# Gated long convolution with residual, then layer norm and routed experts

A Trainium2 kernel in raw Bass, and a series of changes to it. Each change is traced through the code, then its result is given.

The kernel keeps all sixteen batches in `x_sb` and treats them as four groups of four; each group has eight units of two heads, so `CONV` is 32, and Pool, DVE, ACT and PE step through a common range of slots. Pool, DVE and ACT build the `kv` planes from `ct`, PE convolves them with `toep` into PSUM, products go into `terms`, and PE transposes and sums these for the residual. A second norm, the router logits, a shared feed-forward in blocks 0 to 7 and eight experts in blocks 8 to 15 follow, the parts before the experts overlapped with the convolution of later groups. Every engine runs its own instruction stream, and semaphores that count uses in the order of `TP`, `FU` and `norms` order them.

## The inputs

The reference program's inputs, by name, type and shape:

~~~text
x: float32 [16, 128, 256]
ctx_2048: float32 [16, 128, 256]
g_xattn: float32 [1]
g_ffn: float32 [1]
L0_xattn_ssm_kernel: float32 [16, 256]
L0_xattn_D: float32 [16]
L0_ffn_Wg: float32 [256, 8]
L0_ffn_W1: float32 [8, 256, 352]
L0_ffn_W3: float32 [8, 256, 352]
L0_ffn_W2: float32 [8, 352, 256]
L0_ffn_sw1: float32 [256, 352]
L0_ffn_sw3: float32 [256, 352]
L0_ffn_sw2: float32 [352, 256]
~~~

## The kernel

This version passes the check below. Parts that the changes do not touch are left out, as marked.

~~~python
from contextlib import ExitStack
import concourse.bass as bass
from concourse import mybir
F32 = mybir.dt.float32
F32R = mybir.dt.float32r
I32 = mybir.dt.int32
ALU = mybir.AluOpType
ACT = mybir.ActivationFunctionType
AX_X = mybir.AxisListType.X
P = 128
B, CH, L = 16, 128, 256
DH = 8
H = CH // DH
BLK = L // P
NG = 4
GB = B // NG
PL = BLK * GB
NPL = 36
KVH = NPL * PL
QPL = 12
CW = QPL * PL
E, HID, CAP = 8, 352, B * CH // 8
KPAD = L + P - 1
HC = (0, 128, HID - 128)
AGAIN = 2 * 128 - HC[2]
GUW, DW = 2 * 2 * HID, 3 * L
ROW = L + 2
HP = 3 * 128
SHW = 2 * 2 * HP
EPS = 1e-5
UNITS = H // 2
ROUNDED = (4, 5, 6, 7, 8, 10, 12, 14)
DOWN_SPLITS = [("shared", 4)] + [("expert", blk) for blk in ROUNDED if blk >= 8]
CONV = NG * UNITS
THREE_BANKS = 15
XRING, BRING = 4, 4
OUT_OF_RANGE = 4096.0
SPLIT_HIGH, SPLIT_SLOT = 9, 10
SETS = 5
SGS = 3
ROUTER_SLOT = 6
KVQ = 4 * KVH
KVRING = 5
REST_SLOT = 21
TERMS = 8
TURNS = 22
FULL_TERMS = 2
HEADS = 24
TROW = HEADS * 64
EXPERT_SPLIT_SLOT = CONV + 12
DOWN_SLOTS = {CONV + 5: 4, EXPERT_SPLIT_SLOT + 1: 8}
DOWN_LOW_SLOTS = {CONV + 5: 4, EXPERT_SPLIT_SLOT + 2: 8}
STEPS = {
    "ln1_stats": 1, "ln1_scale": 2, "ln1_apply": 2, "turn_q": 5,
    "turn_r0": 1, "turn_r1": 2, "residual0": 2, "residual1": 3, "ln2_stats": 3, "ln2_scale": 4, "ln2_apply": 5,
    "turn_xT": 6, "tokens_low": 7, "logits": 10, "exp": 10, "places": 12, "gate": 12, "scatter": 12,
}
FIRST_STEPS = {"ln2_stats": 3, "ln2_scale": 3, "ln2_apply": 4, "turn_xT": 7, "tokens_low": 8}
THIRD_STEPS = {"ln2_apply": 4, "logits": 9, "exp": 9, "places": 10, "gate": 10, "scatter": 10}
OWN_STEPS = (FIRST_STEPS, {}, THIRD_STEPS)
LAST_STEPS = {
    "turn_r0": 1, "turn_r1": 1, "residual0": 2, "residual1": 2, "ln2_stats": 2, "ln2_scale": 2, "ln2_apply": 2,
    "turn_xT": 4, "tokens_low": 5, "logits": 7, "exp": 7, "gate": 8, "places": 9, "scatter": 9,
}
SCATTER_REST = {24: 0, CONV: 1}
POOL_SUMS = [("ln1", g) for g in range(1, NG)]
PREPARING = ("ln1_stats", "ln1_scale", "ln1_apply", "turn_q")
def due(step, s):
    if step in PREPARING:
        g, late = divmod(s - STEPS[step], UNITS)
        return g + 1 if late == 0 and 0 < g + 1 < NG else -1
    if s == CONV + LAST_STEPS[step]:
        return NG - 1
    for g, own in enumerate(OWN_STEPS):
        if s == UNITS * (g + 1) + own.get(step, STEPS[step]):
            return g
    return -1
def kv_due(s):
    g, i = divmod(s, UNITS)
    return (g + 1, i // 2) if i % 2 == 0 and g + 1 < NG else (-1, 0)
def unit(s):
    g, i = divmod(s, UNITS)
    return g, (i + 4 * (g % 2)) % UNITS
def z_place(s):
    return s % 3 if s < THREE_BANKS else (s - THREE_BANKS) % 2
def z_before(s):
    return max((k for k in range(s) if z_place(k) == z_place(s)), default=-1)
def quarter(g, i):
    return (i + 2 * (g % 2)) % 4
def first_head(g, u):
    return 2 * u + 8 * (g % 2)
def terms_of(g):
    return TERMS if g < FULL_TERMS else TERMS // 2
def shared_uses():
    first = {8 * g + 16 + i - (g == 2): ("gu", 2 * g + i, 2) for g in range(NG - 1) for i in range(2)}
    rest = []
    for g in range(2):
        m, n = 2 * g, 2 * g + 1
        rest += [("gu", m, 0), ("gu", m, 1), ("gu", n, 0), ("y", m, 0), ("gu", n, 1), ("y", n, 0)]
    rest[-3:] = [("gu", 3, 1), ("y", 2, 0)]
    rest += [("gu", 4, 0), ("y", 3, 0), ("gu", 6, 2), ("gu", 7, 2), ("gu", 4, 1), ("gu", 5, 0), ("gu", 5, 1), ("y", 4, 0),
             ("gu", 6, 0), ("gu", 6, 1), ("y", 5, 0), ("gu", 7, 0), ("gu", 7, 1), ("y", 6, 0), ("y", 7, 0)]
    at, s = {}, min(first)
    while rest or s <= max(first):
        if s in first:
            at[s] = first[s]
        elif s >= REST_SLOT:
            at[s] = rest.pop(0)
        s += 1
    return at
SHARED_AT = shared_uses()
SLOTS = max(SHARED_AT) + 1
XE_SLOT = SLOTS - 2
# ... lines 114 to 121 left out
FU = [SHARED_AT[s] for s in sorted(SHARED_AT)]
SHARED_USES = len(FU)
WIDE_USES = sum(s < CONV + 2 for s in SHARED_AT)
FU += expert_uses()
FU_AT = {use: n for n, use in enumerate(FU)}
GU_SEQ = [use for use in FU if use[0] == "gu"]
GU_NUM = {use: n for n, use in enumerate(GU_SEQ)}
SPLIT_SEQ = [use for use in GU_SEQ if use[1] in ROUNDED]
SPLIT_NUM = {use: n for n, use in enumerate(SPLIT_SEQ)}
def use_ahead(n):
    k = max((m for m in range(n) if FU[m][0] == "gu"), default=-1)
    return FU[k] if k >= 0 and FU[k] in SPLIT_NUM and all(FU[m][0] != "gu" for m in range(k + 1, n)) and n == k + 1 else None
def down_number(blk):
    return 0 if blk < 8 else DOWN_SPLITS.index(("expert", blk))
def gu_last(blk):
    return max(FU_AT[("gu", blk, c)] for c in range(3))
# ... lines 138 to 146 left out
TP = transposing_uses()
TP_AT = {use: n for n, use in enumerate(TP)}
BY_ACT = {"q": True, "xT": False, "xe": False, "r": False, "logits": False, "pos": False}
def build(nc, x, ctxt, kpad, skip_d, g_x, g_f, wg, w1, w3, w2, sw1, sw3, sw2, out):
    xd = nc.dram_tensor("xd_scratch", (E * CAP, ROW), F32, kind="Internal").ap()
    kskip = nc.dram_tensor("kskip_scratch", (H, KPAD), F32, kind="Internal").ap()
    out_rows = out.rearrange("b c l -> (b c) l")
    with ExitStack() as ctx:
        def sb(name, shape, dt=F32):
            return ctx.enter_context(nc.sbuf_tensor(name, shape, dt))
        def sem(name):
            return ctx.enter_context(nc.semaphore(name))
        x_sb = sb("x_sb", [P, B, L])
        with ExitStack() as convolving:
            ct = convolving.enter_context(nc.sbuf_tensor("ct", [P, 2, H * CW], F32))
            toep = convolving.enter_context(nc.sbuf_tensor("toep", [P, H, L], F32))
# ... lines 163 to 175 left out
        with ExitStack() as early:
            qr = early.enter_context(nc.sbuf_tensor("qr", [P, 2, H * QPL * PL], F32))
# ... lines 178 to 236 left out
        z = [ctx.enter_context(nc.psum_tensor(f"z{i}", [P, 2, 512], F32)) for i in range(2)]
        fbz = ctx.enter_context(nc.psum_tensor("fbz", [P, 2, 512], F32))
        fb = [fbz[:, i, :] for i in range(2)]
        z_banks = [*z, fbz]
        tp = [ctx.enter_context(nc.psum_tensor(f"tp{i}", [P, 512], F32)) for i in range(2)]
# ... lines 242 to 254 left out
        small_in = sem("small_in")
        gates_in = sem("gates_in")
        gates_copied = sem("gates_copied")
        shared_gu_in = sem("shared_gu_in")
        shared_down_in = sem("shared_down_in")
        gu_in = [sem(f"gu_in{i}") for i in range(SETS)]
        down_in = [sem(f"down_in{i}") for i in range(SETS)]
        router_placed = sem("router_placed")
        lg_copied = sem("lg_copied")
        w_high = sem("w_high")
        w_low_dve = sem("w_low_dve")
        w_low_pool = sem("w_low_pool")
        xd_zeroed = sem("xd_zeroed")
        pool_consts = sem("pool_consts")
        dve_consts = sem("dve_consts")
        tanh_done = sem("tanh_done")
        skip_added = sem("skip_added")
        skip_stored = sem("skip_stored")
        kv_pool = sem("kv_pool")
        kv_dve = sem("kv_dve")
        kv_square = sem("kv_square")
        stats_done = sem("stats_done")
        rstd_done = sem("rstd_done")
        xn_done = sem("xn_done")
        xrow_done = sem("xrow_done")
        xrow_dve = sem("xrow_dve")
        q_done = sem("q_done")
        z_ready = sem("z_ready")
        prods = sem("prods")
        folded = sem("folded")
        expert_memory = sem("expert_memory")
        tp_ready = sem("tp_ready")
        tp_free_act = sem("tp_free_act")
        tp_free_dve = sem("tp_free_dve")
        f_ready = sem("f_ready")
        silu_done = sem("silu_done")
        x_high = sem("x_high")
        f_free = sem("f_free")
        hidden_high = sem("hidden_high")
        hidden_low = sem("hidden_low")
# ... lines 295 to 309 left out
        stored = [sem(f"stored{i}") for i in range(2)]
        def view(t, off, dims, parts=P):
            a = t[:]
            row = a.ap[0][0]
            return bass.AP(a.tensor, a.offset + off, [[row, parts], *dims])
        def tp_wait(eng, n):
            if n >= 2:
                by_act = BY_ACT[TP[n - 2][0]]
                count = sum(BY_ACT[TP[k][0]] == by_act for k in range(n - 1))
                eng.wait_ge(tp_free_act if by_act else tp_free_dve, count)
        def f_bank(n):
            if n < WIDE_USES:
                return fb[n % 2][:, :], n - 2
            m = n - WIDE_USES + WIDE_USES % 2
            k = m % 6
            bank = fb[k][:, :] if k < 2 else z[(k - 2) // 2][:, k % 2, :]
            if m < 2:
                return bank, n - 2
            return bank, (n - 6 if m >= 6 else None)
        def last_bank(t):
            return f_bank(len(FU) - 1 + t)[0]
        def plain(ap):
            return ap.bitcast(F32)
        def turned_high(eng, n):
            eng.wait_ge(x_high, sum(use[0] in ("xT", "xe") for use in TP[:n + 1]))
        def rows(blk, c):
            return HID - 256 if blk >= 8 and c == 2 else P
        def hidden(blk, c):
            return hL[:, blk % 4, :] if c == 2 else hT[:, blk % 2, c, :]
        def hidden_free(eng, blk, c):
            before = blk - (4 if c == 2 else 2)
            if before in ROUNDED:
                eng.wait_ge(hidden_low, SPLIT_NUM[("gu", before, c)] + 1)
            elif before >= 0:
                eng.wait_ge(f_ready, FU_AT[("y", before, 0)] + 1)
        def rounded_hidden(blk, c, low):
            return hid_tail[:, blk % 4, low, :] if c == 2 else hid_head[:, blk % 2, c, low, :]
        def rounded_down(blk, low, first=0, n=DW):
            return down_parts[:, down_number(blk) % 2, low, first:first + n]
        def raw_down(blk):
            return shared_down[:, :] if blk < 8 else down_set[(blk - 8) % SETS]
        def halves_ready(eng, blk):
            eng.wait_ge(hidden_low, 1 + max(SPLIT_NUM[("gu", blk, c)] for c in range(3)))
        norms = [("ln1", 0)]
        for s in range(SLOTS):
            norms += [(what, due(what + "_stats", s)) for what in ("ln1", "ln2") if due(what + "_stats", s) >= 0]
        NORM_AT = {what: n for n, what in enumerate(norms)}
        def norm_read(eng, n):
            what, g = norms[n]
            eng.wait_ge(xn_done if what == "ln1" else xrow_done, g + 1)
            if n == 0:
                eng.wait_ge(xn_dve, 1)
        def load_rows(sp, e):
# ... lines 363 to 365 left out
            if e >= XRING:
                sp.wait_ge(tp_ready, TP_AT[("xe", e - XRING, 0)] + 1)
                sp.wait_ge(tok_done, e - XRING + 1)
                sp.wait_ge(f_free, FU_AT[("y", 8 + e - XRING, 0)] + 1)
            sp.dma_start(xe[:, e % XRING, :, :],
                         xd[e * CAP:(e + 1) * CAP, :].rearrange("(t p) n -> p t n", p=P)).then_inc(xe_in[e % XRING], 16)
        def kv_planes(g, i, o, a, dims_kv, dims_ct):
            return (view(kv, (4 * g + i) % KVRING * KVQ + o, [[KVH, 4], *dims_kv]),
                    view(ct, (g % 2) * H * CW + 4 * quarter(g, i) * CW + a, [[CW, 4], *dims_ct]))
        def kv_products(eng, g, i, first, done):
            n = 4 - first
            dst, left = kv_planes(g, i, 64 * first, 0, [[64, n], [1, 64]], [[0, n], [1, 64]])
            _, right = kv_planes(g, i, 0, PL * first, [], [[PL, n], [1, 64]])
            eng.tensor_tensor(dst, left, right, ALU.mult)
            dst, left = kv_planes(g, i, 256, 0, [[1, 32]], [[1, 32]])
            _, right = kv_planes(g, i, 0, 32, [], [[1, 32]])
            eng.tensor_tensor(dst, left, right, ALU.mult).then_inc(done, 1)
        def kv_place_free(eng, g, i):
            eng.wait_ge(ctx_in[g], 16)
            if 4 * g + i >= KVRING:
                eng.wait_ge(z_ready, 2 * (4 * g + i - KVRING) + 2)
# ... lines 387 to 390 left out
            def mul(row, col, zo, qo, td, zd, qd):
                return eng.tensor_tensor(view(terms, t0 + row * TROW + col, [[64, 2], *td]),
                                         view(src, zo, [[512, 2], *zd]),
                                         view(qr, q0 + qo, [[CW, 2], *qd]), ALU.mult)
# ... lines 395 to 402 left out
        def _(sp):
            def load_ctx(g):
                if g >= 2:
                    sp.wait_ge(kv_pool, 4 * (g - 2) + 3)
                    sp.wait_ge(kv_square, 4 * (g - 2) + 3)
                    if g == 2:
                        sp.wait_ge(kv_dve, 1)
                sp.dma_start(ct[:, g % 2, :], ctxt[g]).then_inc(ctx_in[g], 16)
# ... lines 411 to 417 left out
            def load_toeplitz(k):
                h, n = (4 * k, 4) if k else (2, 2)
                src = bass.AP(kskip.tensor, kskip.offset + h * KPAD, [[1, P], [KPAD, n], [1, L]])
                sp.dma_start(toep[:, h:h + n, :], src).then_inc(toep_in[k], 16)
            def load_gu(dst, a1, a3, done):
                for m, a in ((0, a1), (1, a3)):
                    sp.dma_start(dst[:, m * 2 * HID:(m + 1) * 2 * HID].rearrange("p (k n) -> p k n", k=2),
                                 a.rearrange("(k p) n -> p k n", p=P)).then_inc(done, 16)
            def load_shared_gu():
                raw = shared_gu[:, :].rearrange("p (m k n) -> p m k n", m=2, k=2)
                for m, a in ((0, sw1), (1, sw3)):
                    w = a.rearrange("(k p) n -> p k n", p=P)
                    sp.dma_start(raw[:, m, :, 0:2 * P], w[:, :, 0:2 * P]).then_inc(shared_gu_in, 16)
                    sp.dma_start(raw[:, m, :, 2 * P + AGAIN:HP], w[:, :, 2 * P:HID]).then_inc(shared_gu_in, 16)
            def load_tail(dst, a2, done, first):
                sp.dma_start(dst[:, 0:2 * L].rearrange("p (k n) -> p k n", k=2),
                             a2[0:256, :].rearrange("(k p) n -> p k n", p=P)).then_inc(done, 16)
                sp.dma_start(dst[first:first + HID - 256, 2 * L:3 * L], a2[256:HID, :]).then_inc(done, 16)
            def load_expert(e):
                if e == 0:
                    sp.wait_ge(tp_ready, TP_AT[("r", NG - 1, 1)] + 1)
                if e >= SETS:
                    sp.wait_ge(w_low_dve, e - SETS + 2)
                    sp.wait_ge(f_ready, FU_AT[("y", 8 + e - SETS, 0)] + 1)
                load_gu(gu_set[e % SETS], w1[e], w3[e], gu_in[e % SETS])
                load_tail(down_set[e % SETS], w2[e], down_in[e % SETS], 0)
# ... lines 444 to 467 left out
            for n in range(8):
                if n == 2:
                    for e in range(SETS):
                        load_expert(e)
                sp.wait_ge(f_free, FU_AT[("y", n, 0)] + 1)
                sp.dma_start(out[2 * n:2 * n + 2].rearrange("b c l -> c b l"),
                             x_sb[:, 2 * n:2 * n + 2, :]).then_inc(base_stored, 16)
# ... lines 475 to 484 left out
        def _(pool):
            linked = [0]
            def chain(ins):
                linked[0] += 1
                ins.then_inc(plink, 1)
                pool.wait_ge(plink, linked[0])
            def scale_and_bias(n):
                pool.wait_ge(stats_done, n + 1)
                if n >= 1:
                    norm_read(pool, n - 1)
                if norms[n] in POOL_SUMS:
                    chain(pool.tensor_scalar(veps[:, :], mv[:, :, 1], EPS, None, ALU.add))
                    pool.tensor_scalar(mneg[:, :], mv[:, :, 0], -1.0, None, ALU.mult)
                chain(pool.tensor_tensor(rstd[:, :], veps[:, :], mhalf[:, :], ALU.pow))
                pool.tensor_tensor(nbias[:, :], mneg[:, :], rstd[:, :], ALU.mult).then_inc(rstd_done, 1)
# ... lines 500 to 503 left out
            pool.affine_select(out=anti[:, :], in_=anti[:, :], compare_op=ALU.not_equal, fill=1.0, base=1 - P,
                               pattern=[[1, P]], channel_multiplier=1).then_inc(pool_consts, 1)
            chain(pool.memset(rstd[:, :], 1.0))
            chain(pool.tensor_tensor(rstd[:, :], rstd[:, :], rstd[:, :], ALU.pow))
            pool.wait_ge(dve_consts, 5)
            scale_and_bias(0)
            kv_place_free(pool, 0, 1)
            for c in range(1, 4):
                kv_products(pool, 0, c, 1, kv_pool)
            scale_and_bias(1)
            pool.affine_select(out=tri[:, :], in_=ones[:, :], compare_op=ALU.is_ge, fill=0.0, base=-1,
                               pattern=[[1, P]], channel_multiplier=-1).then_inc(pool_consts, 1)
            pool.iota(ebase[:, :, :], pattern=[[0, GB], [CAP, E]], base=0, channel_multiplier=0,
                      allow_small_or_imprecise_dtypes=True).then_inc(pool_consts, 1)
            pool.iota(prio[:, :, :], pattern=[[0, GB], [-1, E]], base=E, channel_multiplier=0,
                      allow_small_or_imprecise_dtypes=True).then_inc(pool_consts, 1)
            def fold(s):
                g, u = unit(s)
                pool.wait_ge(prods, s + 1)
                low, high = (view(terms, first_head(g, u) * 64 + i * 4 * TROW, [[TROW, 4], [1, 128]])
                             for i in range(2))
                pool.tensor_tensor(low, low, high, ALU.add).then_inc(folded, 1)
            def scatter(g, parts):
                for b in parts:
                    n = GB * g + b
                    pool.indirect_dma_start(
                        out=xd, out_offset=bass.IndirectOffsetOnAxis(ap=dest[:, n:n + 1], axis=0),
                        in_=xrow[:, g % 2, b, :], in_offset=None, bounds_check=E * CAP - 1,
                        oob_is_err=False).then_inc(scattered[g % 2], 16)
            def split_up():
                pool.wait_ge(w_high, 1)
                up = slice(2 * HP, 4 * HP)
                pool.tensor_tensor(wl_gu[0][:, up], shared_gu[:, up], plain(wh_gu[0][:, up]),
                                   ALU.subtract).then_inc(w_low_pool, 1)
            for s in range(SLOTS):
                g, i = kv_due(s)
                if g >= 0:
                    kv_place_free(pool, g, i)
                    kv_products(pool, g, i, 1, kv_pool)
                if 1 <= s <= CONV and unit(s - 1)[0] >= FULL_TERMS:
                    fold(s - 1)
                for what in ("ln1", "ln2"):
                    if due(what + "_scale", s) >= 0 and (what, due(what + "_scale", s)) != ("ln1", 1):
                        scale_and_bias(NORM_AT[(what, due(what + "_scale", s))])
                if s == SLOTS - 1:
                    pool.wait_ge(z_ready, CONV)
                    pool.memset(bg[:, :, :, :], 0.0).then_inc(pool_consts, 1)
                g = due("scatter", s)
                if s in SCATTER_REST:
# ... lines 553 to 566 left out
            def gather(e):
# ... lines 568 to 571 left out
                if e >= BRING:
                    pool.wait_ge(f_free, FU_AT[("y", 8 + e - BRING, 0)] + 1)
                for t in range(2):
                    pool.indirect_dma_start(
# ... lines 576 to 579 left out
            for e in range(E):
                if e + 1 < E:
                    gather(e + 1)
                for t in range(2):
                    pool.wait_ge(f_free, FU_AT[("y", 8 + e, 0)] + 1 + (t if e == E - 1 else 0))
                    pool.indirect_dma_start(
                        out=out_rows, out_offset=bass.IndirectOffsetOnAxis(ap=tok[:, e, t:t + 1], axis=0),
# ... lines 587 to 589 left out
        def _(act):
# ... lines 591 to 598 left out
            def norm1(g):
                def free():
                    if g >= 1:
                        act.wait_ge(tp_ready, TP_AT[("q", g - 1, 1)] + 1)
                normalise(NORM_AT[("ln1", g)], lambda b: xn[:, b, :], free)
            def norm2(g):
                def free():
                    if g == 1:
                        act.wait_ge(xd_zeroed, 16 * 4)
                    if g >= 2:
                        act.wait_ge(scattered[g % 2], 16 * GB)
                normalise(NORM_AT[("ln2", g)], lambda b: xrow[:, g % 2, b, 0:L], free)
            def squares(g, i):
                kv_place_free(act, g, i)
                dst, src = kv_planes(g, i, 0, 0, [[1, 64]], [[1, 64]])
                act.activation(dst, src, ACT.Square).then_inc(kv_square, 1)
            def q_copy(g):
                o = (g % 2) * H * QPL * PL
                if g >= 2:
                    act.wait_ge(prods, UNITS * (g - 1))
                for k in range(BLK):
                    n = TP_AT[("q", g, k)]
# ... lines 621 to 625 left out
                act.activation(view(qr, o + DH * PL, [[QPL * PL, H], [1, 4 * PL]]),
                               view(qr, o, [[QPL * PL, H], [1, 4 * PL]]), ACT.Copy).then_inc(q_done, 1)
            def xT_high(g):
                if g >= 2:
                    act.wait_ge(f_ready, gu_last(2 * (g - 2) + 1) + 1)
                for k in range(2):
                    n = TP_AT[("xT", g, k)]
                    act.wait_ge(tp_ready, n + 1)
                    act.activation(xTh[:, g % 2, k, :], tp[n % 2][:, :], ACT.Copy).then_inc(x_high, 1)
            def exponentials(g):
                act.wait_ge(shifted, g + 1)
                if g >= 1:
                    act.wait_ge(gate_done, g)
                act.activation(ex[:, :, :], sh[:, :, :], ACT.Exp).then_inc(exp_done, 1)
            def silu(n):
                kind, blk, c = FU[n]
                if kind != "gu":
                    return
                k = GU_NUM[FU[n]]
                act.wait_ge(f_ready, n + 1)
                if k >= SGS:
                    act.wait_ge(f_free, FU_AT[GU_SEQ[k - SGS]] + 1)
                bank, _ = f_bank(n)
                if blk < 8 and c == 2:
                    if blk >= 2:
                        act.wait_ge(tp_ready, TP_AT[("logits", blk // 2 - 1, 0)] + 1)
                    act.activation(lgT[:, blk % 2 * 256:(blk % 2 + 1) * 256], bank[0:E, 0:256],
                                   ACT.Copy).then_inc(lg_copied, 1)
                n = rows(blk, c)
                act.activation(sg[0:n, k % SGS, :], bank[0:n, 0:256], ACT.Silu).then_inc(silu_done, 1)
            def hidden_to_high(n):
                use = use_ahead(n)
                if use is None:
                    return
                _, blk, c = use
                act.wait_ge(f_free, FU_AT[use] + 1)
                act.wait_ge(z_ready, CONV)
                before = blk - (4 if c == 2 else 2)
                if before in ROUNDED:
                    act.wait_ge(f_ready, FU_AT[("y", before, 0)] + 1)
                k = rows(blk, c)
                act.activation(rounded_hidden(blk, c, 0)[0:k], hidden(blk, c)[0:k], ACT.Copy).then_inc(hidden_high, 1)
            def down_to_high(blk):
                w = down_number(blk)
                act.wait_ge(z_ready, CONV)
                if blk < 8:
                    act.wait_ge(shared_down_in, 32)
                else:
                    act.wait_ge(down_in[(blk - 8) % SETS], 32 * ((blk - 8) // SETS + 1))
                if w >= 2:
                    last = 7 if w == 2 else DOWN_SPLITS[w - 2][1]
                    act.wait_ge(f_ready, FU_AT[("y", last, 0)] + 1)
                act.activation(rounded_down(blk, 0), raw_down(blk), ACT.Copy).then_inc(down_high, 1)
            def xe_high(e):
                n = TP_AT[("xe", e, 0)]
                act.wait_ge(tp_ready, n + 1)
                act.wait_ge(f_ready, gu_last((5, 7)[e] if e < 2 else 8 + e - 2) + 1)
                act.activation(xTh[:, e % 2, :, 0:CAP], tp[n % 2][:, :].rearrange("p (k n) -> p k n", k=2),
                               ACT.Copy).then_inc(x_high, 1)
            def weights_high(w):
# ... lines 686 to 692 left out
                if e == 0:
                    act.wait_ge(prods, CONV)
                else:
                    act.wait_ge(f_ready, gu_last(8 + e - 2) + 1)
                act.activation(wh_gu[w % 2][:, 0:GUW], gu_set[e % SETS], ACT.Copy).then_inc(w_high, 1)
            act.dma_start(kp[:, :], kpad).then_inc(skip_in, 16)
            act.dma_start(dcol[:, :], bass.AP(skip_d.tensor, skip_d.offset, [[1, H], [1, 1]])).then_inc(skip_in, 16)
            act.dma_start(ct[:, 0, 0:4 * CW], ctxt[0, :, 0:4 * CW]).then_inc(ctx_first, 16)
            act.dma_start(gates[:, 0:1], bass.AP(g_x.tensor, g_x.offset, [[0, 1], [1, 1]])).then_inc(gates_in, 16)
            act.dma_start(gates[:, 1:2], bass.AP(g_f.tensor, g_f.offset, [[0, 1], [1, 1]])).then_inc(gates_in, 16)
# ... lines 703 to 755 left out
        def _(dve):
            linked = [0]
            def chain(ins):
                linked[0] += 1
                ins.then_inc(link, 1)
                dve.wait_ge(link, linked[0])
            def norm_stats(n, first=0):
                what, g = norms[n]
                if n >= 1:
                    dve.wait_ge(rstd_done, n)
                for b in range(first, GB):
                    if n == 0 and b % 2 == 0:
                        dve.wait_ge(x_in[0] if b else x_half, 16)
                    ins = dve.bn_stats(stats[:, b, :], x_sb[:, GB * g + b, :])
                chain(ins)
                for b in range(GB):
                    ins = dve.bn_aggr(mv[:, b, :], stats[:, b, :])
                if norms[n] in POOL_SUMS:
                    ins.then_inc(stats_done, 1)
                    return
                chain(ins)
                dve.tensor_scalar(veps[:, :], mv[:, :, 1], EPS, None, ALU.add)
                dve.tensor_scalar(mneg[:, :], mv[:, :, 0], -1.0, None, ALU.mult).then_inc(stats_done, 1)
# ... lines 779 to 804 left out
            def bcast(t):
                return view(t, 0, [[1, GB], [0, E]])
# ... lines 807 to 842 left out
            def slot_of_token(g):
# ... lines 844 to 851 left out
                dve.scalar_tensor_tensor(out=dest[:, GB * g:GB * (g + 1)], in0=over[:, :], scalar=0.0, in1=mine[:, :],
                                         op0=ALU.add, op1=ALU.add).then_inc(dest_done, 1)
            def feed_forward(n):
                kind, blk, c = FU[n]
                bank, _ = f_bank(n)
                if kind == "gu":
# ... lines 858 to 861 left out
                    dve.tensor_tensor(hidden(blk, c)[0:n, :], bank[0:n, 256:512], sg[0:n, k % SGS, :],
                                      ALU.mult).then_inc(f_free, 1)
                elif blk < 8:
                    dve.wait_ge(f_ready, n + 1)
                    xb = x_sb[:, 2 * blk:2 * blk + 2, :].rearrange("p b l -> p (b l)")
                    dve.scalar_tensor_tensor(out=xb, in0=bank, scalar=tg[:, 1:2], in1=xb,
                                             op0=ALU.mult, op1=ALU.add).then_inc(f_free, 1)
                else:
                    e = blk - 8
                    dve.wait_ge(f_ready, n + 1)
                    dve.wait_ge(gathered[e % BRING], 32 * (e // BRING + 1))
                    if e >= 2:
                        dve.wait_ge(stored[e % 2], 32 * (e // 2))
                    for t in range(2):
                        last = n == len(FU) - 1
                        if last:
                            dve.wait_ge(f_ready, n + 1 + t)
                        ins = dve.scalar_tensor_tensor(
                            out=fin[:, e % 2, t, :], in0=last_bank(t)[:, 0:L] if last else bank[:, t * L:(t + 1) * L],
                            scalar=xe[:, e % XRING, t, L:L + 1], in1=bg[:, e % BRING, t, :],
                            op0=ALU.mult, op1=ALU.add)
                        if last or t == 1:
                            ins.then_inc(f_free, 1)
            def hidden_to_low(n):
                use = use_ahead(n)
# ... lines 887 to 894 left out
            def down_to_low(blk):
                dve.wait_ge(down_high, down_number(blk) + 1)
                dve.tensor_tensor(rounded_down(blk, 1), raw_down(blk), plain(rounded_down(blk, 0)),
                                  ALU.subtract).then_inc(down_low, 1)
            def turned_low(g, k):
                n = TP_AT[("xT", g, k)]
                turned_high(dve, n)
                dve.tensor_tensor(xTl[:, g % 2, k, :], tp[n % 2][:, :], plain(xTh[:, g % 2, k, :]),
                                  ALU.subtract).then_inc(tp_free_dve, 1)
            def expert_tokens_low(e):
                n = TP_AT[("xe", e, 0)]
                turned_high(dve, n)
                dve.tensor_tensor(xTl[:, e % 2, :, 0:CAP], tp[n % 2][:, :].rearrange("p (k n) -> p k n", k=2),
                                  plain(xTh[:, e % 2, :, 0:CAP]), ALU.subtract).then_inc(tp_free_dve, 1)
            def weights_low(w):
                dve.wait_ge(w_high, w + 1)
                raw, cols = (shared_gu, slice(0, 2 * HP)) if w == 0 else (gu_set[(w - 1) % SETS], slice(0, GUW))
                dve.tensor_tensor(wl_gu[w % 2][:, cols], raw[:, cols], plain(wh_gu[w % 2][:, cols]),
                                  ALU.subtract).then_inc(w_low_dve, 1)
            def tokens_of_slots(e):
# ... lines 915 to 917 left out
                ins = dve.scalar_tensor_tensor(out=tok[:, e, :], in0=tv[:, :], scalar=-1.0, in1=v,
                                               op0=ALU.add, op1=ALU.add)
                ins.then_inc(tok_done, 1)
                dve.wait_ge(tok_done, e + 1)
            dve.memset(mhalf[:, :], -0.5).then_inc(dve_consts, 1)
            dve.memset(ones[:, :], 1.0).then_inc(dve_consts, 1)
            dve.memset(zeros, 0.0).then_inc(dve_consts, 1)
            dve.memset(acc[:, 0, :], 0.0).then_inc(dve_consts, 1)
            dve.memset(shared_down[0:AGAIN, 2 * L:3 * L], 0.0).then_inc(dve_consts, 1)
            dve.memset(pads, 0.0).then_inc(dve_consts, 1)
            dve.wait_ge(dve_consts, 5)
            dve.wait_ge(skip_in, 32)
            dve.tensor_tensor(kp[:, P - 1:P], kp[:, P - 1:P], dcol[:, :], ALU.add).then_inc(skip_added, 1)
            dve.wait_ge(pool_consts, 1)
            dve.tensor_scalar(d_of[:, :], ident[0:H, 0:2], dcol[:, 0:1], None, ALU.mult).then_inc(d_chosen, 1)
            norm_stats(0)
            dve.wait_ge(ctx_first, 16)
            kv_products(dve, 0, 0, 0, kv_dve)
            dve.wait_ge(rstd_done, 1)
            for b in range(2, GB):
                ins = dve.tensor_scalar(xn[:, b, :], x_sb[:, b, :], rstd[:, b:b + 1], nbias[:, b:b + 1], ALU.mult, ALU.add)
            ins.then_inc(xn_dve, 1)
            dve.wait_ge(anti_turned, 1)
            dve.wait_ge(d_in, 1)
            dve.wait_ge(toep_first, 16)
            for h in range(2):
                dve.scalar_tensor_tensor(out=toep[:, h, 0:P], in0=fb[0][:, 0:P], scalar=d_bc[:, h:h + 1],
                                         in1=toep[:, h, 0:P], op0=ALU.mult, op1=ALU.add).then_inc(diag_added, 1)
            for s in range(SLOTS):
                for k in range(2):
                    if due(f"residual{k}", s) >= 0:
                        first_residual(due(f"residual{k}", s), k)
# ... lines 950 to 1003 left out
        def _(pe):
            def convolve(s):
                g, u = unit(s)
                i = s % UNITS // 2
                if g == 0 and i == 0:
                    pe.wait_ge(kv_dve, 1)
                else:
                    pe.wait_ge(kv_pool, 4 * g + i)
                    pe.wait_ge(kv_square, 4 * g + i)
                if s == 0:
                    pe.wait_ge(diag_added, 2)
                elif g == 0 and (s == 1 or u % 2 == 0):
                    pe.wait_ge(toep_in[u // 2], 16)
                if z_before(s) >= 0:
                    pe.wait_ge(prods, z_before(s) + 1)
                elif z_place(s) == 2:
                    pe.wait_ge(gates_copied, 1)
                zs = z_banks[z_place(s)]
                for k in range(2):
                    h = 2 * u + k
                    o = (4 * g + i) % KVRING * KVQ + h % 4 * KVH
                    pe.matmul(view(zs, k * 512 + GB, [[PL, NPL], [1, GB]]), toep[:, h, P:2 * P],
                              view(kv, o, [[PL, NPL], [1, GB]]), start=True, stop=False,
                              skip_group_check=True)
                    mm = pe.matmul(zs[:, k, 0:KVH], toep[:, h, 0:P], view(kv, o, [[1, KVH]]),
                                   start=False, stop=True, skip_group_check=True)
                mm.then_inc(z_ready, 1)
            def turn_q(g):
                pe.wait_ge(xn_done, g + 1)
                if g == 0:
                    pe.wait_ge(xn_dve, 1)
                for k in range(BLK):
                    n = TP_AT[("q", g, k)]
                    tp_wait(pe, n)
                    for b in range(GB):
                        mm = pe.transpose(tp[n % 2][:, b * P:(b + 1) * P], xn[:, b, k * P:(k + 1) * P], ident[:, :])
                    mm.then_inc(tp_ready, 1)
            def turn_r(g, k):
                pe.wait_ge(prods, UNITS * (g + 1))
                if g >= FULL_TERMS:
                    pe.wait_ge(folded, UNITS * (g + 1 - FULL_TERMS))
                n = TP_AT[("r", g, k)]
                tp_wait(pe, n)
                for j in range(2 * BLK):
                    b, blk = 2 * k + j // BLK, j % BLK
                    for t in range(terms_of(g)):
                        src = view(terms, t * TROW + first_head(g, 0) * 64 + blk * GB + b, [[PL, CH]])
                        mm = pe.matmul(tp[n % 2][:, j * P:(j + 1) * P], src, ident[:, :], is_transpose=True,
                                       start=(t == 0), stop=(t == terms_of(g) - 1))
                mm.then_inc(tp_ready, 1)
            def turn_xT(g):
                pe.wait_ge(xrow_done, g + 1)
                if g == NG - 1:
                    pe.wait_ge(xrow_dve, 1)
                for k in range(2):
                    n = TP_AT[("xT", g, k)]
                    tp_wait(pe, n)
                    for b in range(GB):
                        mm = pe.transpose(tp[n % 2][:, b * P:(b + 1) * P],
                                          xrow[:, g % 2, b, k * P:(k + 1) * P], ident[:, :])
                    mm.then_inc(tp_ready, 1)
            def wait_xT(g):
                pe.wait_ge(tp_free_dve, sum(not BY_ACT[k[0]] for k in TP[:TP_AT[("xT", g, 1)] + 1]))
            def logits(g):
                n = TP_AT[("logits", g, 0)]
                tp_wait(pe, n)
                pe.wait_ge(lg_copied, 2 * (g + 1))
                for b in range(GB):
                    mm = pe.transpose(tp[n % 2][:, b * E:(b + 1) * E], lgT[:, b * P:(b + 1) * P], ident[0:E, 0:E])
                mm.then_inc(tp_ready, 1)
            def places(g):
                n = TP_AT[("pos", g, 0)]
                tp_wait(pe, n)
# ... lines 1077 to 1084 left out
            def feed_forward(n):
                kind, blk, c = FU[n]
                bank, before = f_bank(n)
                if before is None:
                    pe.wait_ge(prods, CONV)
                elif before >= 0:
                    pe.wait_ge(f_free, before + 1)
                else:
                    pe.wait_ge(prods, THREE_BANKS)
                e = blk - 8
                if kind == "gu":
# ... lines 1096 to 1104 left out
                    first = (blk % 2) * 256 if e < 0 else 0
                    for m in range(2):
                        for k in range(2):
                            col = (m * 2 + k) * (HP if e < 0 else HID) + c * P
                            for j, (wt, xt) in enumerate(((wh_gu, xTh), (wl_gu, xTh), (wh_gu, xTl))):
                                mm = pe.matmul(bank[0:rows(blk, c), m * 256:(m + 1) * 256],
                                               wt[w % 2][:, col:col + rows(blk, c)],
                                               xt[:, place, k, first:first + 256],
                                               start=(k == 0 and j == 0), stop=(k == 1 and j == 2))
                    mm.then_inc(f_ready, 1)
                elif n == len(FU) - 1:
                    pe.wait_ge(down_in[e % SETS], 32 * (e // SETS + 1))
                    pe.wait_ge(f_free, f_bank(n + 1)[1] + 1)
                    for t, c in ((0, 0), (0, 1), (1, 0), (0, 2), (1, 1), (1, 2)):
                        pe.wait_ge(f_free, FU_AT[("gu", blk, c)] + 1)
                        mm = pe.matmul(last_bank(t)[:, 0:L], hidden(blk, c)[0:rows(blk, c), t * P:(t + 1) * P],
                                       down_set[e % SETS][0:rows(blk, c), c * L:(c + 1) * L],
                                       start=(c == 0), stop=(c == 2))
                        if c == 2:
                            mm.then_inc(f_ready, 1)
                elif blk in ROUNDED:
                    halves_ready(pe, blk)
                    pe.wait_ge(down_low, down_number(blk) + 1)
                    for t in range(2):
                        for c in range(3):
                            for j, (h_low, d_low) in enumerate(((0, 0), (0, 1), (1, 0))):
                                mm = pe.matmul(bank[:, t * L:(t + 1) * L],
                                               rounded_hidden(blk, c, h_low)[0:rows(blk, c), t * P:(t + 1) * P],
                                               rounded_down(blk, d_low, c * L, L)[0:rows(blk, c), :],
                                               start=(c == 0 and j == 0), stop=(c == 2 and j == 2))
                    mm.then_inc(f_ready, 1)
                else:
                    pe.wait_ge(f_free, gu_last(blk) + 1)
                    if e < 0:
                        pe.wait_ge(shared_down_in, 32)
# ... lines 1140 to 1142 left out
                    for t in range(2):
                        for c in range(3):
                            mm = pe.matmul(bank[:, t * L:(t + 1) * L],
                                           hidden(blk, c)[0:rows(blk, c), t * P:(t + 1) * P],
                                           down[0:rows(blk, c), c * L:(c + 1) * L], start=(c == 0), stop=(c == 2))
                    mm.then_inc(f_ready, 1)
            def turn_xe(e):
                n = TP_AT[("xe", e, 0)]
                tp_wait(pe, n)
                pe.wait_ge(xe_in[e % XRING], 16 * (e // XRING + 1))
                for k in range(2):
                    for t in range(2):
                        mm = pe.transpose(tp[n % 2][:, k * CAP + t * P:k * CAP + (t + 1) * P],
                                          xe[:, e % XRING, t, k * P:(k + 1) * P], ident[:, :])
                mm.then_inc(tp_ready, 1)
            pe.wait_ge(pool_consts, 2)
            pe.transpose(fb[0][:, 0:P], anti[:, :], ident[:, :]).then_inc(anti_turned, 1)
            def turns(n):
                for _ in range(n):
                    pe.transpose(tp[1][:, 0:P], ident[:, :], ident[:, :])
            turns(TURNS)
            pe.wait_ge(dve_consts, 2)
            pe.wait_ge(d_chosen, 1)
            pe.matmul(fb[1][:, 0:2], ones[0:H, :], d_of[:, :], start=True, stop=True).then_inc(spread, 1)
            turns(TURNS)
            turn_q(0)
            convolve(0)
            pe.wait_ge(d_in, 1)
            pe.wait_ge(gates_in, 32)
            pe.matmul(fb[1][:, 2:4], ones[0:1, :], gates[:, :], start=True, stop=True).then_inc(spread, 1)
            for s in range(SLOTS):
                if 1 <= s < CONV:
                    convolve(s)
                if s in SHARED_AT:
# ... lines 1177 to 1206 left out
def kernel(**inputs):
# ... lines 1208 to 1211 left out
    args = [nc.dram_tensor(name, v.shape, F32, kind="ExternalInput").ap() for name, v in arrays.items()]
    out = nc.dram_tensor("out", (B, CH, L), F32, kind="ExternalOutput").ap()
# ... lines 1214 to 1217 left out
~~~

## The check

Each version is built for the chip and then run in the instruction-level simulator with its race detector on. The run must end, and the outputs must be finite and agree with the reference within bounds. A version can fail by a data race (a PSUM bank conflict among them), a semaphore race, a deadlock, NaN or inf, wrong values, a read of memory that it has not written, or a refusal by the build. The simulator fills memory that was never written with NaN and refuses most reads of bytes that still belong to an earlier tile.

## Change 1, to the kernel above

~~~diff
--- before.py
+++ after.py
@@ -43,7 +43,7 @@
 KVRING = 5
 REST_SLOT = 21
 TERMS = 8
-TURNS = 22
+TURNS, TURNS_BEHIND = 22, 13
 FULL_TERMS = 2
 HEADS = 24
 TROW = HEADS * 64
@@ -55,7 +55,7 @@
     "turn_r0": 1, "turn_r1": 2, "residual0": 2, "residual1": 3, "ln2_stats": 3, "ln2_scale": 4, "ln2_apply": 5,
     "turn_xT": 6, "tokens_low": 7, "logits": 10, "exp": 10, "places": 12, "gate": 12, "scatter": 12,
 }
-FIRST_STEPS = {"ln2_stats": 3, "ln2_scale": 3, "ln2_apply": 4, "turn_xT": 7, "tokens_low": 8}
+FIRST_STEPS = {"ln2_stats": 3, "ln2_scale": 3, "ln2_apply": 4, "turn_xT": 7, "tokens_low": 7}
 THIRD_STEPS = {"ln2_apply": 4, "logits": 9, "exp": 9, "places": 10, "gate": 10, "scatter": 10}
 OWN_STEPS = (FIRST_STEPS, {}, THIRD_STEPS)
 LAST_STEPS = {
@@ -261,6 +261,7 @@
         down_in = [sem(f"down_in{i}") for i in range(SETS)]
         router_placed = sem("router_placed")
         lg_copied = sem("lg_copied")
+        router_ready = sem("router_ready")
         w_high = sem("w_high")
         w_low_dve = sem("w_low_dve")
         w_low_pool = sem("w_low_pool")
@@ -510,13 +511,13 @@
             kv_place_free(pool, 0, 1)
             for c in range(1, 4):
                 kv_products(pool, 0, c, 1, kv_pool)
-            scale_and_bias(1)
             pool.affine_select(out=tri[:, :], in_=ones[:, :], compare_op=ALU.is_ge, fill=0.0, base=-1,
                                pattern=[[1, P]], channel_multiplier=-1).then_inc(pool_consts, 1)
             pool.iota(ebase[:, :, :], pattern=[[0, GB], [CAP, E]], base=0, channel_multiplier=0,
                       allow_small_or_imprecise_dtypes=True).then_inc(pool_consts, 1)
             pool.iota(prio[:, :, :], pattern=[[0, GB], [-1, E]], base=E, channel_multiplier=0,
                       allow_small_or_imprecise_dtypes=True).then_inc(pool_consts, 1)
+            scale_and_bias(1)
             def fold(s):
                 g, u = unit(s)
                 pool.wait_ge(prods, s + 1)
@@ -651,6 +652,9 @@
                         act.wait_ge(tp_ready, TP_AT[("logits", blk // 2 - 1, 0)] + 1)
                     act.activation(lgT[:, blk % 2 * 256:(blk % 2 + 1) * 256], bank[0:E, 0:256],
                                    ACT.Copy).then_inc(lg_copied, 1)
+                act.wait_ge(f_ready, n + 1)
+                if k >= SGS:
+                    act.wait_ge(f_free, FU_AT[GU_SEQ[k - SGS]] + 1)
                 n = rows(blk, c)
                 act.activation(sg[0:n, k % SGS, :], bank[0:n, 0:256], ACT.Silu).then_inc(silu_done, 1)
             def hidden_to_high(n):
@@ -931,12 +935,12 @@
             dve.wait_ge(pool_consts, 1)
             dve.tensor_scalar(d_of[:, :], ident[0:H, 0:2], dcol[:, 0:1], None, ALU.mult).then_inc(d_chosen, 1)
             norm_stats(0)
-            dve.wait_ge(ctx_first, 16)
-            kv_products(dve, 0, 0, 0, kv_dve)
             dve.wait_ge(rstd_done, 1)
             for b in range(2, GB):
                 ins = dve.tensor_scalar(xn[:, b, :], x_sb[:, b, :], rstd[:, b:b + 1], nbias[:, b:b + 1], ALU.mult, ALU.add)
             ins.then_inc(xn_dve, 1)
+            dve.wait_ge(ctx_first, 16)
+            kv_products(dve, 0, 0, 0, kv_dve)
             dve.wait_ge(anti_turned, 1)
             dve.wait_ge(d_in, 1)
             dve.wait_ge(toep_first, 16)
@@ -1111,6 +1115,8 @@
                                                wt[w % 2][:, col:col + rows(blk, c)],
                                                xt[:, place, k, first:first + 256],
                                                start=(k == 0 and j == 0), stop=(k == 1 and j == 2))
+                        if m == 0 and e < 0 and c == 2:
+                            mm.then_inc(router_ready, 1)
                     mm.then_inc(f_ready, 1)
                 elif n == len(FU) - 1:
                     pe.wait_ge(down_in[e % SETS], 32 * (e // SETS + 1))
@@ -1164,7 +1170,7 @@
             pe.wait_ge(dve_consts, 2)
             pe.wait_ge(d_chosen, 1)
             pe.matmul(fb[1][:, 0:2], ones[0:H, :], d_of[:, :], start=True, stop=True).then_inc(spread, 1)
-            turns(TURNS)
+            turns(TURNS_BEHIND)
             turn_q(0)
             convolve(0)
             pe.wait_ge(d_in, 1)
~~~

The change moves the DVE's `kv_products` and Pool's `scale_and_bias(1)` later, shortens the second `turns`, brings the first group's `tokens_low` forward one slot, adds `router_ready` and repeats two waits in `silu`. Two things are to be checked: whether `turn_xT`, `xT_high` and `turned_low` can all complete within one slot, and whether every engine waiting on `kv_dve` or `rstd_done` can still be released.

`UNITS` is 8, so `due` gives group 0 for both `turn_xT` and `tokens_low` at slot 15. `turn_xT(0)` waits for `xrow_done` at 1 and, through `tp_wait`, for two earlier uses of the banks, neither its own. `xT_high(0)` waits only for `tp_ready`, as its `f_ready` wait begins at `g >= 2`; `turned_low` waits for `x_high`. The chain runs PE, ACT, DVE without returning, the first shared use is at slot 16, and the neighbouring `r` uses are at 10 and 17, so the order of frees stands.

`kv_dve` is awaited at 1 by `convolve` and `load_ctx(2)`. The moved call stands behind `rstd_done` at 1, from `scale_and_bias(0)`, and `ctx_first`, from ACT's DMA; neither needs `kv_dve`. `rstd_done` at 2 now follows `tri`, `ebase` and `prio`, which contain no wait, and `norm_stats(1)` needs only 1.

`turns` touches no semaphore, `router_ready` is only raised, and the repeated `silu` waits ask for counts already reached. Every waiter is released.

Verdict: it passes the check.

Result: the version passed the check.

## Change 2, on top of change 1

This one passes the check and is taken as given; a later change starts from it.

~~~diff
--- before.py
+++ after.py
@@ -261,7 +261,6 @@
         down_in = [sem(f"down_in{i}") for i in range(SETS)]
         router_placed = sem("router_placed")
         lg_copied = sem("lg_copied")
-        router_ready = sem("router_ready")
         w_high = sem("w_high")
         w_low_dve = sem("w_low_dve")
         w_low_pool = sem("w_low_pool")
@@ -652,9 +651,6 @@
                         act.wait_ge(tp_ready, TP_AT[("logits", blk // 2 - 1, 0)] + 1)
                     act.activation(lgT[:, blk % 2 * 256:(blk % 2 + 1) * 256], bank[0:E, 0:256],
                                    ACT.Copy).then_inc(lg_copied, 1)
-                act.wait_ge(f_ready, n + 1)
-                if k >= SGS:
-                    act.wait_ge(f_free, FU_AT[GU_SEQ[k - SGS]] + 1)
                 n = rows(blk, c)
                 act.activation(sg[0:n, k % SGS, :], bank[0:n, 0:256], ACT.Silu).then_inc(silu_done, 1)
             def hidden_to_high(n):
@@ -1115,8 +1111,6 @@
                                                wt[w % 2][:, col:col + rows(blk, c)],
                                                xt[:, place, k, first:first + 256],
                                                start=(k == 0 and j == 0), stop=(k == 1 and j == 2))
-                        if m == 0 and e < 0 and c == 2:
-                            mm.then_inc(router_ready, 1)
                     mm.then_inc(f_ready, 1)
                 elif n == len(FU) - 1:
                     pe.wait_ge(down_in[e % SETS], 32 * (e // SETS + 1))
~~~

## Change 3, on top of change 2

~~~diff
--- before.py
+++ after.py
@@ -56,8 +56,9 @@
     "turn_xT": 6, "tokens_low": 7, "logits": 10, "exp": 10, "places": 12, "gate": 12, "scatter": 12,
 }
 FIRST_STEPS = {"ln2_stats": 3, "ln2_scale": 3, "ln2_apply": 4, "turn_xT": 7, "tokens_low": 7}
-THIRD_STEPS = {"ln2_apply": 4, "logits": 9, "exp": 9, "places": 10, "gate": 10, "scatter": 10}
-OWN_STEPS = (FIRST_STEPS, {}, THIRD_STEPS)
+THIRD_STEPS = {"ln2_apply": 4, "turn_xT": 5, "tokens_low": 6, "logits": 8, "exp": 8, "places": 10, "gate": 10, "scatter": 10}
+SECOND_STEPS = {"scatter": 13}
+OWN_STEPS = (FIRST_STEPS, SECOND_STEPS, THIRD_STEPS)
 LAST_STEPS = {
     "turn_r0": 1, "turn_r1": 1, "residual0": 2, "residual1": 2, "ln2_stats": 2, "ln2_scale": 2, "ln2_apply": 2,
     "turn_xT": 4, "tokens_low": 5, "logits": 7, "exp": 7, "gate": 8, "places": 9, "scatter": 9,
@@ -90,9 +91,9 @@
 def first_head(g, u):
     return 2 * u + 8 * (g % 2)
 def terms_of(g):
-    return TERMS if g < FULL_TERMS else TERMS // 2
+    return TERMS if g < FULL_TERMS else TERMS // 4 if g == NG - 1 else TERMS // 2
 def shared_uses():
-    first = {8 * g + 16 + i - (g == 2): ("gu", 2 * g + i, 2) for g in range(NG - 1) for i in range(2)}
+    first = {8 * g + 16 + i - 2 * (g == 2): ("gu", 2 * g + i, 2) for g in range(NG - 1) for i in range(2)}
     rest = []
     for g in range(2):
         m, n = 2 * g, 2 * g + 1
@@ -522,7 +523,13 @@
                 pool.wait_ge(prods, s + 1)
                 low, high = (view(terms, first_head(g, u) * 64 + i * 4 * TROW, [[TROW, 4], [1, 128]])
                              for i in range(2))
-                pool.tensor_tensor(low, low, high, ALU.add).then_inc(folded, 1)
+                ins = pool.tensor_tensor(low, low, high, ALU.add)
+                if g == NG - 1:
+                    chain(ins)
+                    low, high = (view(terms, first_head(g, u) * 64 + i * 2 * TROW, [[TROW, 2], [1, 128]])
+                                 for i in range(2))
+                    ins = pool.tensor_tensor(low, low, high, ALU.add)
+                ins.then_inc(folded, 1)
             def scatter(g, parts):
                 for b in parts:
                     n = GB * g + b
@@ -931,6 +938,8 @@
             dve.wait_ge(pool_consts, 1)
             dve.tensor_scalar(d_of[:, :], ident[0:H, 0:2], dcol[:, 0:1], None, ALU.mult).then_inc(d_chosen, 1)
             norm_stats(0)
+            dve.wait_ge(ctx_first, 16)
+            kv_products(dve, 0, 0, 0, kv_dve)
             dve.wait_ge(rstd_done, 1)
             for b in range(2, GB):
                 ins = dve.tensor_scalar(xn[:, b, :], x_sb[:, b, :], rstd[:, b:b + 1], nbias[:, b:b + 1], ALU.mult, ALU.add)
~~~

The change shifts steps and shared uses of groups 1 and 2, folds the last group's `terms` to two rows, and adds a DVE `kv_products` call before the `xn` scaling, keeping the later one. Two things are to be checked: whether `xTh` and `xTl` are filled before the moved uses read them, and whether `convolve(0)` reads `kv` only after the last DVE write to it.

For group 2, `due` puts `turn_xT` at slot 29 and `tokens_low` at 30, and `first` puts `("gu", 4, 2)` and `("gu", 5, 2)` at 30 and 31. `xT_high(2)` waits for `f_ready` at `gu_last(1) + 1` = 9, the use of slot 27, and `wait_xT(2)` counts the frees that `turned_low` raises. These slots lie far behind the opening code, where `kv` is first written.

`convolve(0)` waits for `kv_dve` at 1, which the added call reaches alone, and for `diag_added` at 2, raised behind both calls. Both calls write the same four planes of `kv` from the same `ct` columns. Between them DVE waits for `rstd_done` at 1, which rests on `stats_done` from `norm_stats(0)`, ahead of the added call, and for `ctx_first`, already met.

No wait of DVE covers the added call's write, so the later call's first write, 256 columns of each plane, races with it. With `ct` unchanged the values agree, so that overlap only breaks the detector's rule. `load_ctx(2)`, which accepts `kv_dve` at 1, needs `kv_pool` and `kv_square` at 3 as well and comes later.

Verdict: it fails with a data race.

Result: the version failed with a data race.

~~~text
RaceCondition: Single-core race (core 0)
WRITE(kv) without proper synchronization with prior op WRITE(kv) which is DVE instruction #19, but this WRITE is only synchronized with DVE instructions through #18.
Prior Instruction I-1028 : DVE TensorTensor wait:S[ctx_first]>=16 out=[dt.float32@kv_set:[[5760, 128], [288, 4], [1, 256]]] in=[dt.float32@ct_set:[[3072, 128], [96, 4], [0, 4], [1, 64]], dt.float32@ct_set:[[3072, 128], [96, 4], [8, 4], [1, 64]]] op=AluOpType.mult 
Current Instruction I-1034 : DVE TensorTensor wait:S[ctx_first]>=16 out=[dt.float32@kv_set:[[5760, 128], [288, 4], [1, 256]]] in=[dt.float32@ct_set:[[3072, 128], [96, 4], [0, 4], [1, 64]], dt.float32@ct_set:[[3072, 128], [96, 4], [8, 4], [1, 64]]] op=AluOpType.mult 
~~~

## Change 4, on top of change 1

~~~diff
--- before.py
+++ after.py
@@ -56,8 +56,9 @@
     "turn_xT": 6, "tokens_low": 7, "logits": 10, "exp": 10, "places": 12, "gate": 12, "scatter": 12,
 }
 FIRST_STEPS = {"ln2_stats": 3, "ln2_scale": 3, "ln2_apply": 4, "turn_xT": 7, "tokens_low": 7}
-THIRD_STEPS = {"ln2_apply": 4, "logits": 9, "exp": 9, "places": 10, "gate": 10, "scatter": 10}
-OWN_STEPS = (FIRST_STEPS, {}, THIRD_STEPS)
+THIRD_STEPS = {"ln2_apply": 4, "logits": 8, "exp": 8, "places": 10, "gate": 10, "scatter": 10}
+SECOND_STEPS = {"scatter": 13}
+OWN_STEPS = (FIRST_STEPS, SECOND_STEPS, THIRD_STEPS)
 LAST_STEPS = {
     "turn_r0": 1, "turn_r1": 1, "residual0": 2, "residual1": 2, "ln2_stats": 2, "ln2_scale": 2, "ln2_apply": 2,
     "turn_xT": 4, "tokens_low": 5, "logits": 7, "exp": 7, "gate": 8, "places": 9, "scatter": 9,
@@ -90,7 +91,7 @@
 def first_head(g, u):
     return 2 * u + 8 * (g % 2)
 def terms_of(g):
-    return TERMS if g < FULL_TERMS else TERMS // 2
+    return TERMS if g < FULL_TERMS else TERMS // 4 if g == NG - 1 else TERMS // 2
 def shared_uses():
     first = {8 * g + 16 + i - (g == 2): ("gu", 2 * g + i, 2) for g in range(NG - 1) for i in range(2)}
     rest = []
@@ -523,7 +524,13 @@
                 pool.wait_ge(prods, s + 1)
                 low, high = (view(terms, first_head(g, u) * 64 + i * 4 * TROW, [[TROW, 4], [1, 128]])
                              for i in range(2))
-                pool.tensor_tensor(low, low, high, ALU.add).then_inc(folded, 1)
+                ins = pool.tensor_tensor(low, low, high, ALU.add)
+                if g == NG - 1:
+                    chain(ins)
+                    low, high = (view(terms, first_head(g, u) * 64 + i * 2 * TROW, [[TROW, 2], [1, 128]])
+                                 for i in range(2))
+                    ins = pool.tensor_tensor(low, low, high, ALU.add)
+                ins.then_inc(folded, 1)
             def scatter(g, parts):
                 for b in parts:
                     n = GB * g + b
~~~

The change folds the last group's `terms` a second time so that `turn_r` sums two rows, moves group 2's `logits` and `exp` one slot earlier, and moves group 1's `scatter` one later. Two things are to be checked: whether `folded` rises only after the second add has its complete inputs, and whether every engine reaches block 5's `lgT` copy before anything that waits on group 2's `logits`.

For group 3 `fold` adds rows 4 to 7 of `terms` into rows 0 to 3 and hands that add to `chain`, which raises `plink` and makes Pool wait for it. Only then are rows 2 and 3 added into rows 0 and 1. The Trainium skill, page "GPSIMD Engine Reference", states that consecutive Pool instructions are no barrier between cores; the `plink` wait is one. `folded` rides on the second add, groups 2 and 3 raise it eight times each, and `turn_r(3)` waits for 8 * (4 - 2) = 16. Its two rows hold all eight terms.

Group 2's `logits` and `exp` now fall in slot 32, where `SHARED_AT` has `("gu", 5, 2)`. `logits(2)` waits for `lg_copied` at 6, and block 5's copy is the sixth. The given loops already carry such a pair: slot 39 has `("gu", 7, 2)` and, by 32 + 7, the last group's `logits` and `exp`. One slot thus reaches the copy ahead of its waiters.

Group 1's `scatter` moves to 29, still ahead of its rest at 32 and of `norm2(3)` at 34.

Verdict: it passes the check.

Result: the version passed the check.

## Change 5, to the kernel above

~~~diff
--- before.py
+++ after.py
@@ -90,7 +90,7 @@
 def first_head(g, u):
     return 2 * u + 8 * (g % 2)
 def terms_of(g):
-    return TERMS if g < FULL_TERMS else TERMS // 2
+    return TERMS if g < FULL_TERMS else TERMS // 4 if g == NG - 1 else TERMS // 2
 def shared_uses():
     first = {8 * g + 16 + i - (g == 2): ("gu", 2 * g + i, 2) for g in range(NG - 1) for i in range(2)}
     rest = []
@@ -261,6 +261,7 @@
         down_in = [sem(f"down_in{i}") for i in range(SETS)]
         router_placed = sem("router_placed")
         lg_copied = sem("lg_copied")
+        router_ready = sem("router_ready")
         w_high = sem("w_high")
         w_low_dve = sem("w_low_dve")
         w_low_pool = sem("w_low_pool")
~~~

The change makes `terms_of` return a quarter of `TERMS` for the last group and declares a semaphore `router_ready` that nothing uses. Two things are to be checked: whether the rows of `terms` that `turn_r` accumulates for group `NG - 1` hold the whole sum after `fold`, and whether the added `router_ready` fits among the semaphores without disturbing another.

`fold` adds rows 4 to 7 of `terms` into rows 0 to 3, four rows of 128 columns for a unit's two heads, and then raises `folded`. For group 3 the eight terms of a head therefore lie in four partial sums, rows 0 to 3. `terms_of(3)` now returns `TERMS // 4` = 2, since `g == NG - 1` selects that branch. `turn_r(3, k)` loops `for t in range(terms_of(g))`, starts its accumulation at `t` = 0 and stops it at `t` = 1.

Rows 2 and 3, which hold terms 2, 3, 6 and 7, are never added. The waits are met as usual: `folded` reaches 16 for `turn_r(3)`, so all engines proceed. The transposed sums in `tp` then lack half of their terms for every head of the last group, batches 12 to 15, and the residual takes them into `x_sb`. Group 2 still sums four rows and is whole.

`router_ready` comes from `sem()` under its own name. The given kernel lacks it, and the diff adds neither an increment nor a wait on it, so no other count changes. The output is wrong for the last four batches.

Verdict: it gives wrong values.

Result: the version gave wrong values.

~~~text
output 0 (16, 128, 256): relative error 5.555e-01 (under 2e-2 is asked for); farthest at (14, 32, 158): 1346.3818359375 for -413.7786560058594
~~~

## Change 6, on top of change 4

~~~diff
--- before.py
+++ after.py
@@ -56,7 +56,7 @@
     "turn_xT": 6, "tokens_low": 7, "logits": 10, "exp": 10, "places": 12, "gate": 12, "scatter": 12,
 }
 FIRST_STEPS = {"ln2_stats": 3, "ln2_scale": 3, "ln2_apply": 4, "turn_xT": 7, "tokens_low": 7}
-THIRD_STEPS = {"ln2_apply": 4, "logits": 8, "exp": 8, "places": 10, "gate": 10, "scatter": 10}
+THIRD_STEPS = {"ln2_apply": 4, "turn_xT": 5, "tokens_low": 6, "logits": 8, "exp": 8, "places": 10, "gate": 10, "scatter": 10}
 SECOND_STEPS = {"scatter": 13}
 OWN_STEPS = (FIRST_STEPS, SECOND_STEPS, THIRD_STEPS)
 LAST_STEPS = {
@@ -93,7 +93,7 @@
 def terms_of(g):
     return TERMS if g < FULL_TERMS else TERMS // 4 if g == NG - 1 else TERMS // 2
 def shared_uses():
-    first = {8 * g + 16 + i - (g == 2): ("gu", 2 * g + i, 2) for g in range(NG - 1) for i in range(2)}
+    first = {8 * g + 16 + i - 2 * (g == 2): ("gu", 2 * g + i, 2) for g in range(NG - 1) for i in range(2)}
     rest = []
     for g in range(2):
         m, n = 2 * g, 2 * g + 1
@@ -262,7 +262,6 @@
         down_in = [sem(f"down_in{i}") for i in range(SETS)]
         router_placed = sem("router_placed")
         lg_copied = sem("lg_copied")
-        router_ready = sem("router_ready")
         w_high = sem("w_high")
         w_low_dve = sem("w_low_dve")
         w_low_pool = sem("w_low_pool")
@@ -659,9 +658,6 @@
                         act.wait_ge(tp_ready, TP_AT[("logits", blk // 2 - 1, 0)] + 1)
                     act.activation(lgT[:, blk % 2 * 256:(blk % 2 + 1) * 256], bank[0:E, 0:256],
                                    ACT.Copy).then_inc(lg_copied, 1)
-                act.wait_ge(f_ready, n + 1)
-                if k >= SGS:
-                    act.wait_ge(f_free, FU_AT[GU_SEQ[k - SGS]] + 1)
                 n = rows(blk, c)
                 act.activation(sg[0:n, k % SGS, :], bank[0:n, 0:256], ACT.Silu).then_inc(silu_done, 1)
             def hidden_to_high(n):
@@ -1122,8 +1118,6 @@
                                                wt[w % 2][:, col:col + rows(blk, c)],
                                                xt[:, place, k, first:first + 256],
                                                start=(k == 0 and j == 0), stop=(k == 1 and j == 2))
-                        if m == 0 and e < 0 and c == 2:
-                            mm.then_inc(router_ready, 1)
                     mm.then_inc(f_ready, 1)
                 elif n == len(FU) - 1:
                     pe.wait_ge(down_in[e % SETS], 32 * (e // SETS + 1))
@@ -1177,7 +1171,7 @@
             pe.wait_ge(dve_consts, 2)
             pe.wait_ge(d_chosen, 1)
             pe.matmul(fb[1][:, 0:2], ones[0:H, :], d_of[:, :], start=True, stop=True).then_inc(spread, 1)
-            turns(TURNS_BEHIND)
+            turns(TURNS)
             turn_q(0)
             convolve(0)
             pe.wait_ge(d_in, 1)
~~~

The change moves group 2's `turn_xT`, `tokens_low` and first two shared uses earlier, restores `TURNS` before `turn_q(0)`, and removes `router_ready` and the repeated waits in `silu`. Two things are to be checked: whether `xTh` and `xTl` are free of group 0's readers and refilled before the moved uses, and whether all engines follow the order of `TP` and `FU` that the new slots give.

Group 2 fills half 0 of `xTh` and `xTl`, which blocks 0 and 1 read. Their last such use, `("gu", 1, 1)`, is at slot 27 as use 8 of `FU`, and `xT_high(2)` waits for `f_ready` at 9; `turned_low` writes `xTl` behind `x_high`. `turn_xT(2)` moves to slot 29, behind `ln2_apply` at 28 and its `xrow_done` at 3. `tokens_low` is at 30, the uses at 30 and 31. All are one slot earlier with unchanged distances, and `turned_low` needs only PE's slot 29 and ACT, so `wait_xT(2)` can be met.

In `TP` the use stays between group 1's `pos` at 28 and group 2's `logits` at 32. In `FU`, `("gu", 2, 1)` moves to 32, ahead of `("y", 2, 0)` at 35, and the engines take their numbers from `FU_AT` and `GU_NUM`. The `hL` places of blocks 4 and 5 wait for `y` of blocks 0 and 1, at slots 26 and 28. `use_ahead` ties `hidden_to_high` for `("gu", 4, 2)` to the next use, now at slot 31; its wait for `z_ready` at 32 is met by `convolve(31)`, the first thing in PE's slot 31, which needs `prods` at 30.

`silu` keeps its head waits for `f_ready` and `f_free`, which cover the copy and the Silu, and `turns(TURNS)` changes no semaphore. The order holds on every engine.

Verdict: it passes the check.

Result: the version passed the check.
